# A change to a kernel

A Trainium2 kernel in raw Bass. Each change is traced through the code before it is run; then its result is given, and at the end why.

## The kernel

This version passes the check below. Parts that the changes do not touch are left out, as marked.

~~~python
from contextlib import ExitStack
import numpy as np
import concourse.bass as bass
from concourse import mybir
F32 = mybir.dt.float32
BF16 = mybir.dt.bfloat16
I32 = mybir.dt.int32
ALU = mybir.AluOpType
ACT = mybir.ActivationFunctionType
AX = mybir.AxisListType
P = 128
D = 128
S = 64
B = 16
NT = B * S // P
HD = 8
NP = 8
NQ = 4
FF = 512
NE = 8
SCALE = float(HD) ** -0.5
STAGES = 3
STEPS = STAGES * NT
RT_EXP = 12
LN_EPS = 1e-5
RMS_EPS = 1e-6
UP = 2 * FF + 2 * 4
NG = 26
NJ = 24
C_ID = 0
C_I2 = C_ID + P
C_MASK = C_I2 + S
C_COS = C_MASK + 512
C_SIN = C_COS + D
C_MA = C_SIN + D
C_M8 = C_MA + 2
C_IOTA = C_M8 + NQ
C_TRI = C_IOTA + P
C_J = C_TRI + P
C_K = C_J + NG
C_LT = C_K + NE
C_P = C_LT + NE * NE
C_T = C_P + 1
C_ORD = C_T + 2 * NT
C_END = C_ORD + NE
def decoder_kernel(nc, t_in, consts, out):
    ctx = ExitStack()
    with ctx:
        def sb(name, shape, dt=F32):
            return ctx.enter_context(nc.sbuf_tensor(name, shape, dt))
        def sem(name):
            return ctx.enter_context(nc.semaphore(name))
        score = ctx.enter_context(nc.psum_tensor("score", [P, 2, 512], F32))
        bank = [score[:, b, :] for b in range(2)] + [
            ctx.enter_context(nc.psum_tensor(f"bank{i}", [P, 512], F32)) for i in range(2, 8)]
# ... lines 56 to 59 left out
        cst = sb("cst", [P, C_END])
# ... lines 61 to 69 left out
        xg = early[:, :].rearrange("q a t e -> q (a t) e")
# ... lines 71 to 99 left out
        res = sb("res", [P, 2, D])
        stats = sb("stats", [P, 2, 6])
        mv = sb("mv", [P, 2, 2])
        rstd = sb("rstd", [P, 2, 5])
        half_neg = sb("half_neg", [P, 1])
        silu_first = sb("silu_first", [P, 1])
        all_in = sb("all_in", [P, 1])
        rope_a = sb("rope_a", [P, D])
        rope_b = sb("rope_b", [P, D])
        sq = sb("sq", [P, D])
        w_up = sb("w_up", [P, NE, UP])
        w_now = sb("w_now", [P, 2, UP])
        bt_raw = sb("bt_raw", [NE * 4, 2, P])
# ... lines 113 to 120 left out
        xm = sb("xm", [P, NT, D])
# ... lines 122 to 124 left out
        rv = sb("rv", [P, 8, NT])
# ... lines 126 to 140 left out
        slot_i = sb("slot_i", [P, 2, NT], I32)
        part_i = sb("part_i", [P, 2, 2 * NT], I32)
        part_f = sb("part_f", [P, 2, 2 * NT])
        lo_hot = sb("lo_hot", [P, 2 * NT, P], BF16)
        hi_hot = sb("hi_hot", [P, 2 * NT, NG])
        hi_p = sb("hi_p", [P, 2 * NT, NG], BF16)
        hi_t = sb("hi_t", [P, 2 * NT, NG], BF16)
        tok_i = sb("tok_i", [P, NG], I32)
        xs = sb("xs", [P, 2, P])
        xgt = sb("xgt", [P, 2, P])
        silu, ht = s_sb, pt_sb
        eo = sb("eo", [P, NJ, D])
        yg = sb("yg", [P, 2 * NT, D])
        acc = xr
        fstats = sb("fstats", [P, NT, 6])
        fmv = sb("fmv", [P, NT, 2])
        frstd = sb("frstd", [P, NT, 2])
        base = x2
        y_out = x1
        in_cst = sem("in_cst")
# ... lines 161 to 169 left out
        c_base = sem("c_base")
# ... lines 171 to 202 left out
        d_st = sem("d_st")
# ... lines 204 to 211 left out
        d_fmv = sem("d_fmv")
        g_feps = sem("g_feps")
        g_frs = sem("g_frs")
# ... lines 215 to 223 left out
        d_ex = sem("d_ex")
        d_xs = sem("d_xs")
        d_hot = sem("d_hot")
        d_tok = sem("d_tok")
        xm_out = sem("xm_out")
        y_zero = sem("y_zero")
        y_out_s = sem("y_out_s")
        g_all = sem("g_all")
        g_gather = sem("g_gather")
        g_yg = [sem(f"g_yg{t}") for t in range(NT)]
        pe_xgt = sem("pe_xgt")
        a_xgt = sem("a_xgt")
        pe_h = sem("pe_h")
        a_silu = sem("a_silu")
        d_hh = sem("d_hh")
        pe_bt = sem("pe_bt")
        a_bt = sem("a_bt")
        d_w = sem("d_w")
        pe_e = sem("pe_e")
        d_eo = sem("d_eo")
        d_fin = sem("d_fin")
        xm_d = nc.dram_tensor("xm_scratch", (NT * P, D), F32, kind="Internal").ap()
        y_d = nc.dram_tensor("y_scratch", (NJ * P, D), F32, kind="Internal").ap()
        block = ctx.enter_context(nc.Block())
        def rstd_sum(n):
            return mv[:, n % 2, 0:1]
        def cnt_rs(n):
            return n + 1 if n < NT else (NT + 2 * (n - NT + 1) if n < 2 * NT else 3 * NT + (n - 2 * NT + 1))
        @block.sync
        def _(sp):
            tiles = "(t c) s e -> (c s) t e"
            sp.dma_start(x_tok[:, :, :], t_in["x"].rearrange(tiles, c=2)).then_inc(in_x, 16)
            sp.dma_start(w_raw[:, :], t_in["L0_attn_W1"]).then_inc(in_w, 16)
            sp.dma_start(w_o[:, 0, :], t_in["L0_attn_W2"]).then_inc(in_w, 16)
            b1 = t_in["L0_attn_b1"].rearrange("(h c d) -> c h d", c=3, d=HD)
            for c in range(3):
                sp.dma_start(bias_col[:, 0, c:c + 1], b1[c].rearrange("h (d u) -> h d u", u=1)).then_inc(in_b, 16)
            for c, n in enumerate(("bq", "bk", "bv")):
                sp.dma_start(bias_col[:, 1, c:c + 1],
                             t_in["L0_xattn_" + n].rearrange("(d u) -> d u", u=1)).then_inc(in_b, 16)
            for r, n in ((bias_row[:, 0, :], "L0_attn_b2"), (bias_row[:, 1, :], "L0_xattn_bo"),
                         (w_norm[:, 0, :], "L0_ffn_norm1_w"), (w_norm[:, 1, :], "L0_ffn_norm2_w")):
                sp.dma_start(r, t_in[n].rearrange("(a e) -> a e", a=1).to_broadcast([P, D])).then_inc(in_w3rd, 16)
            sp.dma_start(w_q[:, 2, :], t_in["L0_ffn_Wq"]).then_inc(in_w3rd, 16)
            sp.dma_start(w_o[:, 2, :], t_in["L0_ffn_Wo"]).then_inc(in_w3rd, 16)
            sp.dma_start(wkv_raw[:, 0, :], t_in["L0_ffn_Wk"]).then_inc(in_w3rd, 16)
            sp.dma_start(wkv_raw[:, 1, :], t_in["L0_ffn_Wv"]).then_inc(in_w3rd, 16)
            sp.dma_start(b_raw[:, :], t_in["L0_ffn_b3"]).then_inc(in_w3rd, 16)
            sp.dma_start(c_tok[:, :, :], t_in["ctx_1024"].rearrange(tiles, c=2)).then_inc(in_ctx, 16)
            sp.dma_start(w_up[:, :, 0:FF], t_in["L0_ffn_W1"].rearrange("e d f -> d e f")).then_inc(in_moe, 16)
            sp.dma_start(w_up[:, :, FF:2 * FF], t_in["L0_ffn_W2"].rearrange("e d f -> d e f")).then_inc(in_moe, 16)
            for k, n in enumerate(("b1", "b2")):
                sp.dma_start(bt_raw[:, k, :], t_in["L0_ffn_" + n].rearrange("e (c f) -> (e c) f", f=P)).then_inc(in_moe, 16)
            for e in range(NE):
                sp.dma_start(w3[:, e, :, :],
                             t_in["L0_ffn_W3"][e].rearrange("(c f) d -> f c d", f=P)).then_inc(in_moe, 16)
            sp.dma_start(rw[:, :], t_in["L0_ffn_router_w"]).then_inc(in_moe, 16)
            sp.dma_start(rb[:, :], t_in["L0_ffn_router_b"].rearrange("(a e) -> a e", a=1)
                         .to_broadcast([P, NE])).then_inc(in_moe, 16)
            sp.wait_ge(c_bparts, 5)
            sp.wait_ge(c_row, 2)
            for k, part in enumerate((b_hi, b_mid, b_lo)):
                sp.dma_start(b_row[k:k + 1, :, :], part[:, :]).then_inc(in_brow, 16)
            sp.wait_ge(c_zero, 9)
            sp.dma_start(y_d.rearrange("(a q) e -> q a e", q=P), eo[:, :, :]).then_inc(y_zero, 16)
            for t in range(NT):
                sp.wait_ge(d_xm, t + 1)
                sp.dma_start(xm_d[t * P:(t + 1) * P, :], xm[:, t, :]).then_inc(xm_out, 16)
            sp.wait_ge(y_zero, 16)
            sp.wait_ge(d_ex, 1)
            last = sp.value_load(last_i[0:1, 0:1], min_val=NT - 1, max_val=NJ // 2 - 1)
            with sp.Fori(0, last + 1) as i:
                sp.wait_ge(d_eo, 2 * i + 2)
                sp.dma_start(y_d.rearrange("(a q) e -> q a e", q=P)[:, bass.ds(i * 2, 2), :],
                             eo[:, bass.ds(i * 2, 2), :]).then_inc(y_out_s, 16)
            for t in range(NT):
                sp.wait_ge(d_fin, t + 1)
                sp.dma_start(out.rearrange(tiles, c=2)[:, t, :], y_out[:, t, :]).then_inc(out_done, 16)
            sp.wait_ge(out_done, 16 * NT)
        MOE_LOADS = 16 * (2 + 2 + NE + 2)
        @block.gpsimd
        def _(pool):
            g = nc.gpsimd
            g.memset(half_neg[:, :], -0.5).then_inc(c_half, 1)
            pool.wait_ge(in_cst, 16)
            pool.wait_ge(in_b, 96)
            pool.wait_ge(c_zero, 8)
            for s in range(3):
                for a in range(2):
                    g.tensor_tensor(bias_qa[:, s, a:a + 1], bias_col[:, s, 0:1], mask_a[:, a:a + 1],
                                    ALU.mult).then_inc(c_bqa, 1)
            def first_residual():
                pool.wait_ge(in_x, 16)
                pool.wait_ge(d_vb, 2)
                g.tensor_tensor(res_b[:, 0, :, :], x_tok[:, :, :],
                                bias_row[:, 0:1, :].to_broadcast([P, NT, D]), ALU.add).then_inc(c_resb, 1)
            def late_setup(i):
                if i < 2:
                    r, c = ((rope_c, C_COS), (rope_s, C_SIN))[i]
                    g.tensor_tensor(r[:, :], cst[:, c:c + D], w_norm[:, 0, :], ALU.mult).then_inc(c_rope, 1)
                elif i < 4:
                    g.tensor_copy((w_k, w_v)[i - 2][:, 2, :].rearrange("e (g r d) -> e g r d", r=4, d=HD),
                                  wkv_raw[:, i - 2, :].rearrange("e (g u d) -> e g u d", u=1, d=HD)
                                  .to_broadcast([P, 4, 4, HD])).then_inc(c_wkv, 1)
                else:
                    if i > 4:
                        pool.wait_ge(c_bparts, i - 4)
                    part = (b_hi, b_mid, b_lo)[(i - 4) // 2]
                    if i % 2 == 0:
                        g.tensor_copy(part[:, :], b_raw[:, :]).then_inc(c_bparts, 1)
                    else:
                        g.tensor_tensor(b_raw[:, :], b_raw[:, :], part[:, :], ALU.subtract).then_inc(c_bparts, 1)
            def expand_keys(n):
                pool.wait_ge(a_k, n + 1)
                if n >= 3:
                    pool.wait_ge(pe_s, 2 * (n - 2))
                g.tensor_tensor(
                    k2[:, n % 3, :, :, :],
                    kt[:, n % 2, :].rearrange("c (b u k) -> c b u k", b=2, u=1).to_broadcast([P, 2, NQ, S]),
                    mask_p.rearrange("c (v p u) -> c v p u", v=1, u=1).to_broadcast([P, 2, NQ, S]),
                    ALU.mult).then_inc(g_k2, 1)
            links = [0]
            def link():
                links[0] += 1
                pool.wait_ge(g_rq, links[0])
            def row_scale(n):
                s, i = n // NT, n % 2
                r = rstd[:, i, :]
                if s < 2:
                    pool.wait_ge(d_mv, n + 1)
                    if n >= 2:
                        pool.wait_ge(a_x, n - 1)
                        if n - 2 >= NT:
                            pool.wait_ge(d_ra, 2 * (n - 2 - NT + 1))
                    g.tensor_scalar(r[:, 0:1], mv[:, i, 1:2], LN_EPS, None, ALU.add).then_inc(g_rq, 1)
                    link()
                    g.tensor_tensor(r[:, 1:2], r[:, 0:1], half_neg[:, :], ALU.pow).then_inc(g_rq, 1)
                    link()
                    g.tensor_scalar(r[:, 4:5], mv[:, i, 0:1], r[:, 1:2], -1.0, ALU.mult, ALU.mult).then_inc(g_rs, 1)
                    if s == 1:
                        pool.wait_ge(g_rs, cnt_rs(n) - 1)
                        g.tensor_tensor(r[:, 2:3], r[:, 1:2], r[:, 1:2], ALU.mult).then_inc(g_rq, 1)
                        link()
                        g.tensor_tensor(r[:, 2:3], r[:, 2:3], mv[:, i, 1:2], ALU.mult).then_inc(g_rq, 1)
                        link()
                        g.tensor_scalar(r[:, 2:3], r[:, 2:3], RMS_EPS, None, ALU.add).then_inc(g_rq, 1)
                        link()
                        g.tensor_tensor(r[:, 3:4], r[:, 2:3], half_neg[:, :], ALU.pow).then_inc(g_rs, 1)
                else:
                    pool.wait_ge(a_sq, n - 2 * NT + 1)
                    pool.wait_ge(d_ra, 2 * NT)
                    if n - 2 >= 2 * NT:
                        pool.wait_ge(d_xm, n - 2 - 2 * NT + 1)
                    g.tensor_scalar(r[:, 0:1], rstd_sum(n), 1.0 / D, RMS_EPS, ALU.mult, ALU.add).then_inc(g_rq, 1)
                    link()
                    g.tensor_tensor(r[:, 1:2], r[:, 0:1], half_neg[:, :], ALU.pow).then_inc(g_rs, 1)
            def rotate(n):
                t = n - NT
                if 0 <= t < NT:
                    pool.wait_ge(d_ra, 2 * (t + 1))
                    ra = rope_a[:, :].rearrange("q (h e) -> q h e", e=2)
                    rbb = rope_b[:, :].rearrange("q (h e) -> q h e", e=2)
                    half = D // 2
                    g.tensor_tensor(xr[:, t, 0:half], ra[:, :, 0], rbb[:, :, 1], ALU.subtract).then_inc(g_xr, 1)
                    g.tensor_tensor(xr[:, t, half:D], rbb[:, :, 0], ra[:, :, 1], ALU.add).then_inc(g_xr, 1)
            def add_bias(n):
                if n < NT:
                    pool.wait_ge(a_x, n + 1)
                    g.tensor_tensor(res_b[:, 1, n, :], x1[:, n, :], bias_row[:, 1, :], ALU.add).then_inc(c_resb, 1)
            def last_scale(a, b):
                pool.wait_ge(d_fmv, b)
                g.tensor_scalar(frstd[:, a:b, 0], fmv[:, a:b, 1], LN_EPS, None, ALU.add).then_inc(g_feps, 1)
                pool.wait_ge(g_feps, 1 if a == 0 else 2)
                g.tensor_tensor(frstd[:, a:b, 1], frstd[:, a:b, 0], half_neg[:, :].to_broadcast([P, b - a]),
                                ALU.pow).then_inc(g_frs, 1)
            expand_keys(0)
            expand_keys(1)
            first_residual()
            for it in range(STEPS + 3):
# ... lines 403 to 410 left out
                    late_setup(it - 3)
            for t in range(NT):
                pool.wait_ge(d_res, 2 * NT + t + 1)
                g.tensor_tensor(base[:, t, :], h3[:, t, :], x2[:, t, :], ALU.add).then_inc(c_base, 1)
            pool.wait_ge(xm_out, 16 * NT)
            pool.wait_ge(d_tok, 1)
            for j in range(NG):
                pool.indirect_dma_start(xg[:, j, :], None, xm_d[:, :],
                                        bass.IndirectOffsetOnAxis(ap=tok_i[:, j:j + 1], axis=0)).then_inc(g_gather, 16)
                if j % 2 == 1:
                    pool.wait_ge(g_gather, 16 * (j + 1))
            pool.wait_ge(d_ex, 1)
            last = pool.value_load(last_i[0:1, 0:1], min_val=NT - 1, max_val=NJ // 2 - 1)
            pool.wait_ge(y_out_s, last * 16 + 16)
            g.tensor_tensor(all_in[:, :], half_neg[:, :], half_neg[:, :], ALU.mult).then_inc(g_all, 1)
            pool.wait_ge(g_all, 1)
            for t in range(NT):
                for k in range(2):
                    pool.indirect_dma_start(yg[:, 2 * t + k, :], None, y_d[:, :],
                                            bass.IndirectOffsetOnAxis(ap=slot_i[:, k, t:t + 1], axis=0)).then_inc(g_yg[t], 16)
            last_scale(0, NT - 1)
            last_scale(NT - 1, NT)
        @block.tensor
        def _(pe):
            mm = nc.tensor.matmul
            def turn(o, i, idn):
                return mm(o, i, idn, start=True, stop=True, is_transpose=True)
            def turn_x(n):
                s, t = n // NT, n % NT
# ... lines 440 to 454 left out
            def project(n):
# ... lines 456 to 469 left out
                mm(ps_qkv[:, P:2 * P], w_k[:, s, :], kv, start=True, stop=True)
                mm(ps_v, kv, w_v[:, s, :], start=True, stop=True).then_inc(pe_qkv, 1)
            def scores(n):
                i = n % 3
# ... lines 474 to 488 left out
            def turn_p(n, b):
                m = 2 * n + b
                pe.wait_ge(d_s, n + 1)
                if m >= 2:
                    pe.wait_ge(a_pt, m - 1)
                for j in range(4):
                    k = turn(ps_pt[b][:, j * P:(j + 1) * P], s_sb[:, b, j * P:(j + 1) * P], ident)
                k.then_inc(pe_pt, 1)
# ... lines 497 to 516 left out
            def out_proj(n):
                s, i = n // NT, n % 2
                if n == 0:
                    pe.wait_ge(d_vb, 2)
                if n >= 1:
                    pe.wait_ge(d_res, n)
                pe.wait_ge(d_o, n + 1)
                mm(ps_y[:, 0:P], ot_sb[:, i, :], w_o[:, s, :], start=True, stop=True).then_inc(pe_y, 1)
            def value_bias():
                pe.wait_ge(in_b, 96)
                pe.wait_ge(in_w, 32)
                for s in range(2):
                    k = mm(ps_y[:, s * P:(s + 1) * P], bias_col[:, s, 2:3].to_broadcast([P, P]), w_o[:, s, :],
                           start=True, stop=True)
                k.then_inc(pe_vb, 1)
            def route_turn(h):
                for t in range(4 * h, 4 * h + 4):
                    pe.wait_ge(d_xm, t + 1)
                    k = turn(ps_pt[h][:, (t % 4) * P:(t % 4 + 1) * P], xm[:, t, :], ident)
                k.then_inc(pe_rt_turn, 1)
            def route_logits(h):
                pe.wait_ge(a_rt_copy, h + 1)
                pe.wait_ge(in_moe, MOE_LOADS)
                for t in range(4 * h, 4 * h + 4):
                    k = mm(ps_qkv[:, t * NE:(t + 1) * NE], xmt[:, t, :], rw[:, :], start=True, stop=True)
                k.then_inc(pe_lg, 1)
# ... lines 543 to 587 left out
            pe.wait_ge(d_hot, 2)
            for c in range(2 * NT):
                pe.wait_ge(d_hot, 3 + c)
                mm(ps_tok, lo_hot[:, c, :], hi_p[:, c, :], start=(c == 0), stop=False)
                k = mm(ps_tok, lo_hot[:, c, :], hi_t[:, c, :], start=False, stop=(c == 2 * NT - 1))
            k.then_inc(pe_tok, 1)
            ps_h1, ps_h2 = [bank[0], bank[2]], [bank[1], bank[3]]
            ps_e, ps_xgt = [bank[5], bank[6]], bank[7]
            def turn_slots():
                for u in range(2):
                    k = turn(ps_xgt[:, u * P:(u + 1) * P], xs[:, u, :], ident)
                k.then_inc(pe_xgt, 1)
            def up(u):
                for dst, o in ((ps_h1, 0), (ps_h2, FF)):
                    for c in range(4):
                        k = mm(dst[u][:, c * P:(c + 1) * P], w_now[:, u, o + c * P:o + (c + 1) * P], xgt[:, u, :],
                               start=True, stop=True)
                    k.then_inc(pe_h, 1)
            def down(u, e, done):
                dst = ps_e[u][:, 0:D]
                mm(dst, ones_bf[:, :], b_row[:, bass.ds(e, 1), :].rearrange("d a f -> d (a f)"),
                   start=True, stop=False)
                for c in range(4):
                    pe.wait_ge(d_hh, done + c + 1)
                    k = mm(dst, ht[:, u, c * P:(c + 1) * P], w3[:, bass.ds(e, 1), c, :].rearrange("d a f -> d (a f)"),
                           start=False, stop=(c == 3))
                k.then_inc(pe_e, 1)
            def experts_of(i):
                w = pe.value_load(quad_i[0:1, bass.ds(i, 1)], min_val=0, max_val=NE ** 4 - 1)
                return tuple(pe.snap((w >> 3 * k) & 7) for k in range(4))
# ... lines 618 to 635 left out
            with pe.Fori(0, last) as i:
                _, before_b, ea, _ = experts_of(i)
                pe.wait_ge(a_xgt, 2 * i + 3)
                pe.wait_ge(d_w, 2 * i + 3)
                pe.wait_ge(d_hh, 8 * i + 4)
                up(0)
                pe.wait_ge(d_eo, 2 * i + 1)
                down(1, before_b, 8 * i + 4)
                pe.wait_ge(d_xs, i + 3)
                pe.wait_ge(a_xgt, 2 * i + 4)
                turn_slots()
                pe.wait_ge(d_w, 2 * i + 4)
                up(1)
                down(0, ea, 8 * i + 8)
            _, _, _, eb = experts_of(last - 1)
            pe.wait_ge(d_eo, 2 * last)
            down(1, eb, 8 * last + 4)
        @block.scalar
        def _(act):
            A = nc.scalar.activation
            act.dma_start(cst[:, :], consts).then_inc(in_cst, 16)
            for c, n in enumerate(("wq", "wk", "wv", "wo")):
                act.dma_start(wx_raw[:, c, :], t_in["L0_xattn_" + n]).then_inc(in_wx, 16)
            def copy_xt(n):
                act.wait_ge(pe_xt, n + 1)
                if n >= 2:
                    act.wait_ge(pe_qkv, n - 1)
                w = 2 if n // NT == 1 else 1
                A(xt[:, n % 2, 0:w, :].rearrange("c x t -> c (x t)"), ps_xt[:, 0:w * P], ACT.Copy).then_inc(a_xt, 1)
# ... lines 665 to 677 left out
            def exponent(n, b):
                m = 2 * n + b
                act.wait_ge(pe_pt, m + 1)
                if n >= 1:
                    act.wait_ge(pe_o, n)
                A(pt_sb[:, b, :], ps_pt[b][:, :], ACT.Exp, scale=SCALE).then_inc(a_pt, 1)
# ... lines 684 to 697 left out
            def finish(n):
                s, t, i = n // NT, n % NT, n % 2
                act.wait_ge(g_rs, cnt_rs(n) - s)
                A((x1, x2)[s][:, t, :], res[:, i, :], ACT.Identity, bias=rstd[:, i, 4:5],
                  scale=rstd[:, i, 1:2]).then_inc(a_x, 1)
            def square(n):
                t = n - 2 * NT
                act.wait_ge(d_res, n + 1)
                if t >= 1:
                    act.wait_ge(a_sq, t)
                if t >= 2:
                    act.wait_ge(g_rs, cnt_rs(n - 2))
                A(sq[:, :], h3[:, t, :], ACT.Square, accum_out=mv[:, n % 2, 0:1]).then_inc(a_sq, 1)
# ... lines 711 to 737 left out
            act.wait_ge(d_rt, RT_EXP)
            A(rv[:, 3, :], rv[:, 2, :], ACT.Exp).then_inc(a_rt, 1)
            act.wait_ge(c_half, 1)
            A(silu_first[:, :], half_neg[:, :], ACT.Silu)
# ... lines 742 to 745 left out
            def copy_slots(u):
                A(xgt[:, u, :], bank[7][:, u * P:(u + 1) * P], ACT.Copy).then_inc(a_xgt, 1)
            def gate(u):
                for c in range(4):
                    k = A(silu[:, u, c * P:(c + 1) * P], ps_h1[u][:, c * P:(c + 1) * P], ACT.Silu,
                          bias=w_now[:, u, 2 * FF + c:2 * FF + c + 1])
                    k.then_inc(a_silu, 1)
# ... lines 753 to 779 left out
        def _(dve):
            v = nc.vector
            def row_max(n):
                dve.wait_ge(pe_s, 2 * (n + 1))
                if n >= 1:
                    dve.wait_ge(d_s, n)
                v.tensor_reduce(smax[:, :, :], score[:, :, :].rearrange("q b (p k) -> q b p k", k=S),
                                AX.X, ALU.max).then_inc(d_mx, 1)
            def minus_max(n):
                dve.wait_ge(d_mx, n + 1)
                if n >= 1:
                    dve.wait_ge(pe_pt, 2 * n)
                v.tensor_tensor(s_sb[:, :, :].rearrange("q b (p k) -> q (b p) k", k=S),
                                score[:, :, :].rearrange("q b (p k) -> q (b p) k", k=S),
                                smax[:, :, :].rearrange("q b (p u) -> q (b p) u", u=1).to_broadcast([P, 2 * NP, S]),
                                ALU.subtract).then_inc(d_s, 1)
            def norm_o(n):
                i = n % 2
                dve.wait_ge(pe_o, n + 1)
                if n >= 2:
                    dve.wait_ge(d_o, n - 1)
                v.reciprocal(rsum[:, i, :], ps_o[:, P:2 * P]).then_inc(d_rs, 1)
                dve.wait_ge(d_rs, n + 1)
                if n >= 2:
                    dve.wait_ge(pe_y, n - 1)
                v.tensor_tensor(ot_sb[:, i, :], ps_o[:, 0:P], rsum[:, i, :], ALU.mult).then_inc(d_o, 1)
            def fold_value_bias():
                dve.wait_ge(pe_vb, 1)
                dve.wait_ge(in_w3rd, 16 * 9)
                for s in range(2):
                    v.tensor_tensor(bias_row[:, s, :], ps_y[:, s * P:(s + 1) * P], bias_row[:, s, :],
                                    ALU.add).then_inc(d_vb, 1)
            def add_res(n):
                s, t, i = n // NT, n % NT, n % 2
                dve.wait_ge(pe_y, n + 1)
                if s < 2:
                    dve.wait_ge(c_resb, 1 if s == 0 else t + 2)
                    if n >= 2:
                        dve.wait_ge(a_x, n - 1)
                    v.tensor_tensor(res[:, i, :], ps_y[:, 0:P], res_b[:, s, t, :], ALU.add).then_inc(d_res, 1)
                    dve.wait_ge(d_res, n + 1)
                    v.bn_stats(stats[:, i, :], res[:, i, :]).then_inc(d_st, 1)
                    dve.wait_ge(d_st, n + 1)
                    if n >= 2:
                        dve.wait_ge(g_rs, cnt_rs(n - 2))
                    v.bn_aggr(mv[:, i, :], stats[:, i, :]).then_inc(d_mv, 1)
                else:
                    dve.wait_ge(a_x, NT + t + 1)
                    v.tensor_tensor(h3[:, t, :], ps_y[:, 0:P], x2[:, t, :], ALU.add).then_inc(d_res, 1)
            def rope(n):
                t, i = n - NT, n % 2
                if 0 <= t < NT:
# ... lines 832 to 837 left out
                    for r, w in ((rope_a, rope_c), (rope_b, rope_s)):
                        v.scalar_tensor_tensor(r[:, :], x2[:, t, :], rstd[:, i, 3:4], w[:, :],
                                               ALU.mult, ALU.mult).then_inc(d_ra, 1)
            def pre_norm(n):
                t, i = n - 2 * NT, n % 2
                if t >= 0:
                    dve.wait_ge(g_rs, cnt_rs(n))
                    v.scalar_tensor_tensor(xm[:, t, :], h3[:, t, :], rstd[:, i, 1:2], w_norm[:, 1, :],
                                           ALU.mult, ALU.mult).then_inc(d_xm, 1)
            v.memset(vbd[:, :, :, :, :], 0.0).then_inc(c_zero, 1)
            v.memset(ones_d[:, :, :], 0.0).then_inc(c_zero, 1)
# ... lines 849 to 857 left out
            v.memset(bias_col[:, 2, :], 0.0).then_inc(c_zero, 1)
            v.memset(eo[:, :, :], 0.0).then_inc(c_zero, 1)
            v.memset(all1_bf[:, :], 1.0).then_inc(c_hot, 1)
            dve.wait_ge(in_cst, 16)
            v.tensor_copy(same_q[:, :].rearrange("r (a q) -> r a q", a=2),
                          fold2.rearrange("r (u q) -> r u q", u=1).to_broadcast([P, 2, S])).then_inc(c_bf, 1)
            v.tensor_copy(mask_bf[:, :], cst[:, C_MASK:C_MASK + 512]).then_inc(c_bf, 1)
            v.tensor_copy(tri_bf[:, :], cst[:, C_TRI:C_TRI + P]).then_inc(c_hot, 1)
            v.tensor_copy(iota_bf[:, :], cst[:, C_IOTA:C_IOTA + P]).then_inc(c_hot, 1)
            dve.wait_ge(in_w, 32)
            wv = w_raw[:, :].rearrange("e (h c d) -> e c h d", c=3, d=HD)
# ... lines 869 to 882 left out
            chain = [0]
            def link(ins):
                chain[0] += 1
                ins.then_inc(d_rt, 1)
                dve.wait_ge(d_rt, chain[0])
            dve.wait_ge(pe_lg, 2)
            full = [P, NT, NE]
            lg = logit[:, :, :]
            def bc(ap):
                return ap.rearrange("q (t u) -> q t u", u=1).to_broadcast(full)
            dve.wait_ge(in_moe, MOE_LOADS)
            v.tensor_tensor(lg, ps_qkv[:, 0:NT * NE].rearrange("q (t e) -> q t e", e=NE),
                            rb[:, :].rearrange("q (u e) -> q u e", u=1).to_broadcast(full),
                            ALU.add).then_inc(d_lg, 1)
            dve.wait_ge(d_lg, 1)
            order = cst[:, C_ORD:C_ORD + NE].rearrange("q (u e) -> q u e", u=1).to_broadcast(full)
            def pick(src, vmax, one_hot):
                link(v.tensor_reduce(vmax, src, AX.X, ALU.max))
                link(v.tensor_tensor(rt[:, 0, :, :], src, bc(vmax), ALU.is_equal))
                link(v.tensor_tensor(rt[:, 1, :, :], rt[:, 0, :, :], order, ALU.mult))
                link(v.tensor_reduce(rv[:, 7, :], rt[:, 1, :, :], AX.X, ALU.max))
                link(v.tensor_tensor(one_hot, rt[:, 1, :, :], bc(rv[:, 7, :]), ALU.is_equal))
# ... lines 905 to 908 left out
            assert chain[0] == RT_EXP, chain
            v.tensor_tensor(sel[:, :, :], rt[:, 2, :, :], rt[:, 4, :, :], ALU.add).then_inc(d_sel, 1)
            dve.wait_ge(pe_rank, 1)
            pairs8 = [P, NE, NE]
            def rows(c, n):
                return cst[:, c:c + n].rearrange("q (u e) -> q u e", u=1)
# ... lines 915 to 935 left out
            link(v.tensor_tensor(hi_hot[:, :, :], rows(C_J, NG).to_broadcast(hot),
                                 part_f[:, 1, :].rearrange("q (c u) -> q c u", u=1).to_broadcast(hot), ALU.is_equal))
            v.tensor_scalar(hi_p[:, :, :], hi_hot[:, :, :], cst[:, C_P:C_P + 1], None, ALU.mult).then_inc(d_hot, 1)
            v.tensor_tensor(hi_t[:, :, :], hi_hot[:, :, :],
                            cst[:, C_T:C_T + 2 * NT].rearrange("q (c u) -> q c u", u=1).to_broadcast(hot),
                            ALU.mult).then_inc(d_hot, 1)
            dve.wait_ge(c_hot, 3)
            for c in range(2 * NT):
                v.tensor_scalar(lo_hot[:, c, :], iota_bf[:, :], part_f[:, 0, c:c + 1], None,
                                ALU.is_equal).then_inc(d_hot, 1)
            dve.wait_ge(pe_tok, 1)
            v.tensor_copy(tok_i[:, :], bank[7][:, 0:NG]).then_inc(d_tok, 1)
            ex = [1, NG, NE]
            link(v.tensor_tensor(ex_f[:, :, :], first[0:1, :].rearrange("q (u e) -> q u e", u=1).to_broadcast(ex),
# ... lines 950 to 959 left out
            link(v.scalar_tensor_tensor(last_i[:, 1:2], first[0:1, NE - 1:NE], -1.0, n_tiles[0:1, NE - 1:NE],
                                        ALU.add, ALU.add))
            v.tensor_scalar(last_i[:, 0:1], last_i[:, 1:2], 1, None, ALU.logical_shift_right).then_inc(d_ex, 1)
            dve.wait_ge(a_rt, 1)
            link(v.tensor_scalar(rv[:, 4, :], rv[:, 3, :], 1.0, None, ALU.add))
            link(v.reciprocal(rv[:, 5, :], rv[:, 4, :]))
            link(v.tensor_tensor(rv[:, 6, :], rv[:, 3, :], rv[:, 5, :], ALU.mult))
            ps_h2, ps_e = [bank[1], bank[3]], [bank[5], bank[6]]
            def take_slots(j):
                v.tensor_scalar(xs[:, :, :], xg[:, bass.ds(j, 2), :], 0.0, None, ALU.add).then_inc(d_xs, 1)
            def load_up(u, e):
                v.tensor_copy(w_now[:, u, :], w_up[:, bass.ds(e, 1), :].rearrange("d a f -> d (a f)")).then_inc(d_w, 1)
            def pair_of(i):
                w = dve.value_load(pair_i[0:1, bass.ds(i, 1)], min_val=0, max_val=NE ** 2 - 1)
                return dve.snap(w & 7), dve.snap((w >> 3) & 7)
            def hidden(u, done):
                for c in range(4):
                    dve.wait_ge(a_silu, done + c + 1)
                    v.scalar_tensor_tensor(ht[:, u, c * P:(c + 1) * P], ps_h2[u][:, c * P:(c + 1) * P],
                                           w_now[:, u, 2 * FF + 4 + c:2 * FF + 5 + c], silu[:, u, c * P:(c + 1) * P],
                                           ALU.add, ALU.mult).then_inc(d_hh, 1)
            def keep_out(u, j):
                v.tensor_scalar(eo[:, bass.ds(j, 1), :].rearrange("q a e -> q (a e)"), ps_e[u][:, 0:D],
                                0.0, None, ALU.add).then_inc(d_eo, 1)
            dve.wait_ge(in_moe, MOE_LOADS)
            dve.wait_ge(a_bt, 1)
            dve.wait_ge(d_ex, 1)
            ea, eb = pair_of(0)
            load_up(0, ea)
            load_up(1, eb)
            dve.wait_ge(g_gather, 32)
            take_slots(0)
            dve.wait_ge(g_gather, 64)
            dve.wait_ge(pe_xgt, 1)
            take_slots(2)
            ea, eb = pair_of(1)
            dve.wait_ge(pe_h, 2)
            hidden(0, 0)
            dve.wait_ge(d_hh, 4)
            load_up(0, ea)
            dve.wait_ge(pe_h, 4)
            hidden(1, 4)
            dve.wait_ge(d_hh, 8)
            load_up(1, eb)
            dve.wait_ge(y_zero, 16)
            last = dve.value_load(last_i[0:1, 0:1], min_val=NT - 1, max_val=NJ // 2 - 1)
            dve.wait_ge(pe_e, 1)
            keep_out(0, 0)
            with dve.Fori(0, last) as i:
                ea, eb = pair_of(i + 2)
                dve.wait_ge(g_gather, 32 * i + 96)
                dve.wait_ge(pe_xgt, i + 2)
                take_slots(2 * i + 4)
                dve.wait_ge(pe_h, 4 * i + 6)
                dve.wait_ge(pe_e, 2 * i + 1)
                hidden(0, 8 * i + 8)
                dve.wait_ge(pe_e, 2 * i + 2)
                keep_out(1, 2 * i + 1)
                dve.wait_ge(d_hh, 8 * i + 12)
                load_up(0, ea)
                dve.wait_ge(pe_h, 4 * i + 8)
                hidden(1, 8 * i + 12)
                dve.wait_ge(pe_e, 2 * i + 3)
                keep_out(0, 2 * i + 2)
                dve.wait_ge(d_hh, 8 * i + 16)
                load_up(1, eb)
            dve.wait_ge(pe_e, 2 * last + 2)
            keep_out(1, 2 * last + 1)
            fin = [2 * NT]
            def step(ins):
                fin[0] += 1
                ins.then_inc(d_st, 1)
                dve.wait_ge(d_st, fin[0])
            def normalise(t):
                dve.wait_ge(g_frs, 1 if t < NT - 1 else 2)
                v.tensor_scalar(y_out[:, t, :], acc[:, t, :], fmv[:, t, 0:1], frstd[:, t, 1:2],
                                ALU.subtract, ALU.mult).then_inc(d_fin, 1)
            dve.wait_ge(c_base, NT)
            for t in range(NT):
                if t == NT - 1:
                    for n in range(NT // 2):
                        normalise(n)
                dve.wait_ge(g_yg[t], 32)
                step(v.scalar_tensor_tensor(acc[:, t, :], yg[:, 2 * t, :], rv[:, 5, t:t + 1], base[:, t, :],
                                            ALU.mult, ALU.add))
                step(v.scalar_tensor_tensor(acc[:, t, :], yg[:, 2 * t + 1, :], rv[:, 6, t:t + 1], acc[:, t, :],
                                            ALU.mult, ALU.add))
                step(v.bn_stats(fstats[:, t, :], acc[:, t, :]))
                v.bn_aggr(fmv[:, t, :], fstats[:, t, :]).then_inc(d_fmv, 1)
            for n in range(NT // 2, NT):
                normalise(n)
def _consts():
    c = np.zeros((P, C_END), np.float32)
    r = np.arange(P)
    c[:, C_ID:C_ID + P] = np.eye(P)
    c[r, C_I2 + r % S] = 1
    q, k = r[:, None] % S, np.arange(512)[None, :] % S
    c[:, C_MASK:C_MASK + 512] = np.where(k <= q, 0.0, -1e30)
    half = P // 2
    theta = (np.float32(1.0) / np.float32(10000.0) ** (np.arange(half, dtype=np.float32) / np.float32(half)))
    ang = (r % S).astype(np.float32)[:, None] * theta[None, :].astype(np.float32)
    c[:, C_COS:C_COS + P] = np.repeat(np.cos(ang), 2, axis=1)
    c[:, C_SIN:C_SIN + P] = np.repeat(np.sin(ang), 2, axis=1)
    c[r, C_MA + (r // HD) % 2] = 1
    c[r, C_M8 + (r // (2 * HD)) % NQ] = 1
    c[:, C_IOTA:C_IOTA + P] = r
    c[:, C_TRI:C_TRI + P] = r[:, None] < r[None, :]
    c[:, C_J:C_J + NG] = np.arange(NG)
    c[:, C_K:C_K + NE] = P * np.arange(NE)
    e = np.arange(NE)
    c[:, C_LT:C_LT + NE * NE] = (e[None, :] < e[:, None]).ravel()
    c[:, C_P] = r
    c[:, C_T:C_T + 2 * NT] = P * (np.arange(2 * NT) % NT)
    c[:, C_ORD:C_ORD + NE] = NE - e
    return c
def kernel(**inputs):
    import concourse.bacc as bacc
    from concourse.bass_utils import run_bass_kernel_spmd
    nc = bacc.Bacc("TRN2", target_bir_lowering=False, num_devices=1)
    arrays, t_in = {}, {}
    for name, a in inputs.items():
        a = np.ascontiguousarray(a)
        arrays["in_" + name] = a
        t_in[name] = nc.dram_tensor("in_" + name, a.shape, mybir.dt.from_np(a.dtype), kind="ExternalInput").ap()
    arrays["in_consts"] = _consts()
    consts = nc.dram_tensor("in_consts", (P, C_END), F32, kind="ExternalInput").ap()
    out = nc.dram_tensor("out", (B, S, D), F32, kind="ExternalOutput").ap()
    decoder_kernel(nc, t_in, consts, out)
    r = run_bass_kernel_spmd(nc, [arrays], core_ids=[0])
    return r.results[0]["out"]
~~~

## The check

Each version is built for the chip and then run in the instruction-level simulator with its race detector on. The run must end, and the outputs must be finite and agree with the reference within bounds. A version can fail by a data race, a semaphore race, a deadlock, NaN or inf, wrong values, a read of memory that it has not written, or a refusal by the build. The simulator fills memory that was never written with NaN and refuses most reads of bytes that still belong to an earlier tile. The race detector takes semaphore waits and drains, with what follows from them, as order. Queue order serves between TensorE's matmuls and transposes, except in the row-tile case below; on another engine it does not order a compute instruction's write after an earlier compute instruction's read, whatever the distance. It also counts as data races, when nothing orders them, two engines on one PSUM bank and 32-partition quadrant, reads included; two matmuls from different row tiles of one tiling mode into one bank and quadrant; and two Pool instructions in which different Q7 cores both read or both write the same 16 partitions, the cores being counted from each operand's start partition. A wait on an engine's compute instruction covers its earlier compute instructions. Most reads of SBUF or PSUM bytes last written under another tensor's name are refused, padding included.

## Change 1, to the kernel above

~~~diff
--- before.py
+++ after.py
@@ -26,6 +26,8 @@
 RMS_EPS = 1e-6
 UP = 2 * FF + 2 * 4
 NG = 26
+SURE = NT - 1
+NE_KEPT = 2 * SURE - 1
 NJ = 24
 C_ID = 0
 C_I2 = C_ID + P
@@ -42,7 +44,9 @@
 C_P = C_LT + NE * NE
 C_T = C_P + 1
 C_ORD = C_T + 2 * NT
-C_END = C_ORD + NE
+C_U = C_ORD + NE
+C_END = C_U + 1
+SPARE = NT * P
 def decoder_kernel(nc, t_in, consts, out):
     ctx = ExitStack()
     with ctx:
@@ -146,11 +150,18 @@
         hi_p = sb("hi_p", [P, 2 * NT, NG], BF16)
         hi_t = sb("hi_t", [P, 2 * NT, NG], BF16)
         tok_i = sb("tok_i", [P, NG], I32)
+        spare = sb("spare", [P, NG])
+        row_now = sb("row_now", [P, 2], I32)
+        row_i = sb("row_i", [P, NG], I32)
+        gate_r = sb("gate_r", [P, 2, 2 * NT])
+        gate_p = sb("gate_p", [P, 3, 2 * NT], BF16)
+        hi_g = sb("hi_g", [P, 2 * NT, 3, NG], BF16)
+        g_slot = sb("g_slot", [P, NG])
         xs = sb("xs", [P, 2, P])
         xgt = sb("xgt", [P, 2, P])
         silu, ht = s_sb, pt_sb
-        eo = sb("eo", [P, NJ, D])
-        yg = sb("yg", [P, 2 * NT, D])
+        eo = sb("eo", [P, NE_KEPT, D])
+        eo_last = sb("eo_last", [P, 2, D])
         acc = xr
         fstats = sb("fstats", [P, NT, 6])
         fmv = sb("fmv", [P, NT, 2])
@@ -227,7 +238,11 @@
         d_tok = sem("d_tok")
         xm_out = sem("xm_out")
         y_zero = sem("y_zero")
-        y_out_s = sem("y_out_s")
+        g_sc = sem("g_sc")
+        d_gate = sem("d_gate")
+        d_gp = sem("d_gp")
+        pe_gate = sem("pe_gate")
+        d_row = sem("d_row")
         g_all = sem("g_all")
         g_gather = sem("g_gather")
         g_yg = [sem(f"g_yg{t}") for t in range(NT)]
@@ -242,8 +257,8 @@
         pe_e = sem("pe_e")
         d_eo = sem("d_eo")
         d_fin = sem("d_fin")
-        xm_d = nc.dram_tensor("xm_scratch", (NT * P, D), F32, kind="Internal").ap()
-        y_d = nc.dram_tensor("y_scratch", (NJ * P, D), F32, kind="Internal").ap()
+        xm_d = nc.dram_tensor("xm_scratch", (NT * P + 1, D), F32, kind="Internal").ap()
+        y_d = nc.dram_tensor("y_scratch", (SPARE + P, D), F32, kind="Internal").ap()
         block = ctx.enter_context(nc.Block())
         def rstd_sum(n):
             return mv[:, n % 2, 0:1]
@@ -285,17 +300,20 @@
             for k, part in enumerate((b_hi, b_mid, b_lo)):
                 sp.dma_start(b_row[k:k + 1, :, :], part[:, :]).then_inc(in_brow, 16)
             sp.wait_ge(c_zero, 9)
-            sp.dma_start(y_d.rearrange("(a q) e -> q a e", q=P), eo[:, :, :]).then_inc(y_zero, 16)
+            sp.dma_start(xm_d[0:1, :], eo[0:1, 0, :]).then_inc(y_zero, 16)
+            sp.dma_start(y_d[SPARE:SPARE + P, :], eo[:, 0, :]).then_inc(y_zero, 16)
             for t in range(NT):
                 sp.wait_ge(d_xm, t + 1)
-                sp.dma_start(xm_d[t * P:(t + 1) * P, :], xm[:, t, :]).then_inc(xm_out, 16)
-            sp.wait_ge(y_zero, 16)
+                sp.dma_start(xm_d[1 + t * P:1 + (t + 1) * P, :], xm[:, t, :]).then_inc(xm_out, 16)
+            sp.wait_ge(c_base, NT)
+            sp.dma_start(y_d[0:SPARE, :].rearrange("(t q) e -> q t e", q=P), base[:, :, :]).then_inc(y_zero, 16)
             sp.wait_ge(d_ex, 1)
             last = sp.value_load(last_i[0:1, 0:1], min_val=NT - 1, max_val=NJ // 2 - 1)
-            with sp.Fori(0, last + 1) as i:
-                sp.wait_ge(d_eo, 2 * i + 2)
-                sp.dma_start(y_d.rearrange("(a q) e -> q a e", q=P)[:, bass.ds(i * 2, 2), :],
-                             eo[:, bass.ds(i * 2, 2), :]).then_inc(y_out_s, 16)
+            y_row = y_d[0:SPARE, :].rearrange("(t q) e -> q t e", q=P)
+            sp.wait_ge(y_zero, 48)
+            sp.wait_ge(g_sc, last * 32 + 32)
+            for t in range(NT):
+                sp.dma_start(acc[:, t, :], y_row[:, t, :]).then_inc(g_yg[t], 16)
             for t in range(NT):
                 sp.wait_ge(d_fin, t + 1)
                 sp.dma_start(out.rearrange(tiles, c=2)[:, t, :], y_out[:, t, :]).then_inc(out_done, 16)
@@ -390,10 +408,10 @@
                 if n < NT:
                     pool.wait_ge(a_x, n + 1)
                     g.tensor_tensor(res_b[:, 1, n, :], x1[:, n, :], bias_row[:, 1, :], ALU.add).then_inc(c_resb, 1)
-            def last_scale(a, b):
+            def last_scale(k, a, b):
                 pool.wait_ge(d_fmv, b)
                 g.tensor_scalar(frstd[:, a:b, 0], fmv[:, a:b, 1], LN_EPS, None, ALU.add).then_inc(g_feps, 1)
-                pool.wait_ge(g_feps, 1 if a == 0 else 2)
+                pool.wait_ge(g_feps, k + 1)
                 g.tensor_tensor(frstd[:, a:b, 1], frstd[:, a:b, 0], half_neg[:, :].to_broadcast([P, b - a]),
                                 ALU.pow).then_inc(g_frs, 1)
             expand_keys(0)
@@ -414,22 +432,44 @@
                 g.tensor_tensor(base[:, t, :], h3[:, t, :], x2[:, t, :], ALU.add).then_inc(c_base, 1)
             pool.wait_ge(xm_out, 16 * NT)
             pool.wait_ge(d_tok, 1)
-            for j in range(NG):
-                pool.indirect_dma_start(xg[:, j, :], None, xm_d[:, :],
-                                        bass.IndirectOffsetOnAxis(ap=tok_i[:, j:j + 1], axis=0)).then_inc(g_gather, 16)
-                if j % 2 == 1:
-                    pool.wait_ge(g_gather, 16 * (j + 1))
+            def gather(i):
+                if i >= 1:
+                    pool.wait_ge(g_gather, 32 * i)
+                for j in (2 * i, 2 * i + 1):
+                    pool.indirect_dma_start(xg[:, j, :], None, xm_d[:, :],
+                                            bass.IndirectOffsetOnAxis(ap=tok_i[:, j:j + 1], axis=0)).then_inc(g_gather, 16)
+            def scatter(idx, src):
+                pool.indirect_dma_start(y_d[:, :], bass.IndirectOffsetOnAxis(ap=idx, axis=0), src, None,
+                                        compute_op=ALU.add).then_inc(g_sc, 16)
+            for i in range(4):
+                gather(i)
+            pool.wait_ge(d_row, 2)
+            pool.wait_ge(y_zero, 48)
+            for i in range(SURE):
+                gather(i + 4)
+                for u in range(2):
+                    j = 2 * i + u
+                    pool.wait_ge(d_eo, j + 1)
+                    if j >= 1:
+                        pool.wait_ge(g_sc, 16 * j)
+                    scatter(row_i[:, j:j + 1], eo[:, j, :] if j < NE_KEPT else eo_last[:, u, :])
+            for i in range(SURE + 4, NG // 2):
+                gather(i)
             pool.wait_ge(d_ex, 1)
             last = pool.value_load(last_i[0:1, 0:1], min_val=NT - 1, max_val=NJ // 2 - 1)
-            pool.wait_ge(y_out_s, last * 16 + 16)
-            g.tensor_tensor(all_in[:, :], half_neg[:, :], half_neg[:, :], ALU.mult).then_inc(g_all, 1)
-            pool.wait_ge(g_all, 1)
-            for t in range(NT):
-                for k in range(2):
-                    pool.indirect_dma_start(yg[:, 2 * t + k, :], None, y_d[:, :],
-                                            bass.IndirectOffsetOnAxis(ap=slot_i[:, k, t:t + 1], axis=0)).then_inc(g_yg[t], 16)
-            last_scale(0, NT - 1)
-            last_scale(NT - 1, NT)
+            def all_done():
+                g.tensor_tensor(all_in[:, :], half_neg[:, :], half_neg[:, :], ALU.mult).then_inc(g_all, 1)
+            all_done()
+            with pool.Fori(SURE, last + 1) as i:
+                for u in range(2):
+                    pool.wait_ge(g_sc, 32 * i + 16 * u)
+                    pool.wait_ge(g_all, 2 * i + u + 1 - 2 * SURE)
+                    pool.wait_ge(d_eo, 2 * i + 1 + u)
+                    all_done()
+                    pool.wait_ge(y_zero, 48)
+                    scatter(row_now[:, u:u + 1], eo_last[:, u, :])
+            for k in range(3):
+                last_scale(k, 3 * k, min(3 * k + 3, NT))
         @block.tensor
         def _(pe):
             mm = nc.tensor.matmul
@@ -591,6 +631,12 @@
                 mm(ps_tok, lo_hot[:, c, :], hi_p[:, c, :], start=(c == 0), stop=False)
                 k = mm(ps_tok, lo_hot[:, c, :], hi_t[:, c, :], start=False, stop=(c == 2 * NT - 1))
             k.then_inc(pe_tok, 1)
+            ps_gate = bank[6][:, 0:3 * NG]
+            pe.wait_ge(d_gp, 1)
+            for c in range(2 * NT):
+                k = mm(ps_gate, lo_hot[:, c, :], hi_g[:, c, :, :].rearrange("q r j -> q (r j)"),
+                       start=(c == 0), stop=(c == 2 * NT - 1))
+            k.then_inc(pe_gate, 1)
             ps_h1, ps_h2 = [bank[0], bank[2]], [bank[1], bank[3]]
             ps_e, ps_xgt = [bank[5], bank[6]], bank[7]
             def turn_slots():
@@ -640,6 +686,7 @@
                 pe.wait_ge(d_hh, 8 * i + 4)
                 up(0)
                 pe.wait_ge(d_eo, 2 * i + 1)
+                pe.wait_ge(d_gate, 1)
                 down(1, before_b, 8 * i + 4)
                 pe.wait_ge(d_xs, i + 3)
                 pe.wait_ge(a_xgt, 2 * i + 4)
@@ -964,6 +1011,25 @@
             link(v.tensor_scalar(rv[:, 4, :], rv[:, 3, :], 1.0, None, ALU.add))
             link(v.reciprocal(rv[:, 5, :], rv[:, 4, :]))
             link(v.tensor_tensor(rv[:, 6, :], rv[:, 3, :], rv[:, 5, :], ALU.mult))
+            gates = rv[:, 5:7, :].rearrange("q k t -> q (k t)")
+            link(v.tensor_copy(gate_p[:, 0, :], gates))
+            link(v.tensor_tensor(gate_r[:, 0, :], gates, gate_p[:, 0, :], ALU.subtract))
+            link(v.tensor_copy(gate_p[:, 1, :], gate_r[:, 0, :]))
+            link(v.tensor_tensor(gate_r[:, 1, :], gate_r[:, 0, :], gate_p[:, 1, :], ALU.subtract))
+            link(v.tensor_copy(gate_p[:, 2, :], gate_r[:, 1, :]))
+            part = [P, 2 * NT, 3, NG]
+            v.tensor_tensor(hi_g[:, :, :, :], hi_hot[:, :, :].rearrange("q c (u j) -> q c u j", u=1).to_broadcast(part),
+                            gate_p[:, :, :].rearrange("q r (c u) -> q c r u", u=1).to_broadcast(part),
+                            ALU.mult).then_inc(d_gp, 1)
+            def slot_gates():
+                dve.wait_ge(pe_gate, 1)
+                v.tensor_reduce(g_slot[:, :], bank[6][:, 0:3 * NG].rearrange("q (r j) -> q j r", r=3),
+                                AX.X, ALU.add).then_inc(d_gate, 1)
+            def slot_rows():
+                v.tensor_scalar(spare[:, :], tok_i[:, :], 0.0, cst[:, C_U:C_U + 1],
+                                ALU.is_equal, ALU.mult).then_inc(d_row, 1)
+                dve.wait_ge(d_row, 1)
+                v.scalar_tensor_tensor(row_i[:, :], tok_i[:, :], -1.0, spare[:, :], ALU.add, ALU.add).then_inc(d_row, 1)
             ps_h2, ps_e = [bank[1], bank[3]], [bank[5], bank[6]]
             def take_slots(j):
                 v.tensor_scalar(xs[:, :, :], xg[:, bass.ds(j, 2), :], 0.0, None, ALU.add).then_inc(d_xs, 1)
@@ -980,7 +1046,12 @@
                                            ALU.add, ALU.mult).then_inc(d_hh, 1)
             def keep_out(u, j):
                 v.tensor_scalar(eo[:, bass.ds(j, 1), :].rearrange("q a e -> q (a e)"), ps_e[u][:, 0:D],
-                                0.0, None, ALU.add).then_inc(d_eo, 1)
+                                g_slot[:, bass.ds(j, 1)], None, ALU.mult).then_inc(d_eo, 1)
+            def last_row(u, j):
+                v.tensor_copy(row_now[:, u:u + 1], row_i[:, bass.ds(j, 1)]).then_inc(d_row, 1)
+            def keep_last(u, j):
+                v.tensor_scalar(eo_last[:, u, :], ps_e[u][:, 0:D], g_slot[:, bass.ds(j, 1)], None,
+                                ALU.mult).then_inc(d_eo, 1)
             dve.wait_ge(in_moe, MOE_LOADS)
             dve.wait_ge(a_bt, 1)
             dve.wait_ge(d_ex, 1)
@@ -989,6 +1060,9 @@
             load_up(1, eb)
             dve.wait_ge(g_gather, 32)
             take_slots(0)
+            slot_rows()
+            slot_gates()
+            dve.wait_ge(d_gate, 1)
             dve.wait_ge(g_gather, 64)
             dve.wait_ge(pe_xgt, 1)
             take_slots(2)
@@ -1001,11 +1075,11 @@
             hidden(1, 4)
             dve.wait_ge(d_hh, 8)
             load_up(1, eb)
-            dve.wait_ge(y_zero, 16)
+            dve.wait_ge(y_zero, 48)
             last = dve.value_load(last_i[0:1, 0:1], min_val=NT - 1, max_val=NJ // 2 - 1)
             dve.wait_ge(pe_e, 1)
             keep_out(0, 0)
-            with dve.Fori(0, last) as i:
+            def turn_of(i, kept):
                 ea, eb = pair_of(i + 2)
                 dve.wait_ge(g_gather, 32 * i + 96)
                 dve.wait_ge(pe_xgt, i + 2)
@@ -1013,41 +1087,54 @@
                 dve.wait_ge(pe_h, 4 * i + 6)
                 dve.wait_ge(pe_e, 2 * i + 1)
                 hidden(0, 8 * i + 8)
+                if not kept:
+                    dve.wait_ge(g_sc, 32 * i)
+                    last_row(1, 2 * i + 1)
                 dve.wait_ge(pe_e, 2 * i + 2)
-                keep_out(1, 2 * i + 1)
+                if kept:
+                    keep_out(1, 2 * i + 1)
+                else:
+                    keep_last(1, 2 * i + 1)
                 dve.wait_ge(d_hh, 8 * i + 12)
                 load_up(0, ea)
                 dve.wait_ge(pe_h, 4 * i + 8)
                 hidden(1, 8 * i + 12)
+                if not kept:
+                    dve.wait_ge(g_sc, 32 * i + 16)
+                    last_row(0, 2 * i + 2)
                 dve.wait_ge(pe_e, 2 * i + 3)
-                keep_out(0, 2 * i + 2)
+                if kept:
+                    keep_out(0, 2 * i + 2)
+                else:
+                    keep_last(0, 2 * i + 2)
                 dve.wait_ge(d_hh, 8 * i + 16)
                 load_up(1, eb)
+            with dve.Fori(0, SURE - 1) as i:
+                turn_of(i, True)
+            with dve.Fori(SURE - 1, last) as i:
+                turn_of(i, False)
+            dve.wait_ge(g_sc, 32 * last)
+            last_row(1, 2 * last + 1)
             dve.wait_ge(pe_e, 2 * last + 2)
-            keep_out(1, 2 * last + 1)
-            fin = [2 * NT]
-            def step(ins):
-                fin[0] += 1
-                ins.then_inc(d_st, 1)
-                dve.wait_ge(d_st, fin[0])
+            keep_last(1, 2 * last + 1)
+            def spread(t):
+                dve.wait_ge(g_yg[t], 16)
+                v.bn_stats(fstats[:, t, :], acc[:, t, :]).then_inc(d_st, 1)
+            def mean_var(t):
+                dve.wait_ge(d_st, 2 * NT + t + 1)
+                v.bn_aggr(fmv[:, t, :], fstats[:, t, :]).then_inc(d_fmv, 1)
             def normalise(t):
-                dve.wait_ge(g_frs, 1 if t < NT - 1 else 2)
+                dve.wait_ge(g_frs, t // 3 + 1)
                 v.tensor_scalar(y_out[:, t, :], acc[:, t, :], fmv[:, t, 0:1], frstd[:, t, 1:2],
                                 ALU.subtract, ALU.mult).then_inc(d_fin, 1)
-            dve.wait_ge(c_base, NT)
-            for t in range(NT):
-                if t == NT - 1:
-                    for n in range(NT // 2):
-                        normalise(n)
-                dve.wait_ge(g_yg[t], 32)
-                step(v.scalar_tensor_tensor(acc[:, t, :], yg[:, 2 * t, :], rv[:, 5, t:t + 1], base[:, t, :],
-                                            ALU.mult, ALU.add))
-                step(v.scalar_tensor_tensor(acc[:, t, :], yg[:, 2 * t + 1, :], rv[:, 6, t:t + 1], acc[:, t, :],
-                                            ALU.mult, ALU.add))
-                step(v.bn_stats(fstats[:, t, :], acc[:, t, :]))
-                v.bn_aggr(fmv[:, t, :], fstats[:, t, :]).then_inc(d_fmv, 1)
-            for n in range(NT // 2, NT):
-                normalise(n)
+            for t in range(NT + 1):
+                if t < NT:
+                    spread(t)
+                if t >= 1:
+                    mean_var(t - 1)
+            normalise(0)
+            for t in range(1, NT):
+                normalise(t)
 def _consts():
     c = np.zeros((P, C_END), np.float32)
     r = np.arange(P)
@@ -1068,9 +1155,10 @@
     c[:, C_K:C_K + NE] = P * np.arange(NE)
     e = np.arange(NE)
     c[:, C_LT:C_LT + NE * NE] = (e[None, :] < e[:, None]).ravel()
-    c[:, C_P] = r
+    c[:, C_P] = 1 + r
     c[:, C_T:C_T + 2 * NT] = P * (np.arange(2 * NT) % NT)
     c[:, C_ORD:C_ORD + NE] = NE - e
+    c[:, C_U] = SPARE + 1 + r
     return c
 def kernel(**inputs):
     import concourse.bacc as bacc
~~~

### Trace

1. The diff, by hunk (NT = 8, NG = 26).
- SURE = 7, NE_KEPT = 13; new column C_U; SPARE = 1024.
- New SBUF tensors `spare`, `row_now`, `row_i`, `gate_r`, `gate_p`, `hi_g`, `g_slot`, `eo_last`; `eo` shrinks to 13 tiles; `yg` goes.
- `y_out_s` goes; `g_sc`, `d_gate`, `d_gp`, `pe_gate`, `d_row` come.
- `xm_d` has 1025 rows, `y_d` 1152.
- SP: three DMAs on `y_zero` (`xm_d` row 0, spare rows, `base`); `xm` rows shift by 1; `acc` is reloaded from `y_d` on `g_yg[t]`.
- `last_scale` takes k.
- Pool: gathers in pairs, accumulating scatters on `g_sc`, a Fori from 7.
- PE: `ps_gate` in bank 6, 78 columns; a `d_gate` wait in the loop.
- DVE: gate split, `slot_gates`, `slot_rows`, `keep_last`, `last_row`, two loops, new tail.
- Constants: C_P = 1 + r, C_U = 1025 + r.

2. Space. 9 net `eo` tiles and 16 `yg` tiles of 512 B leave; `hi_g` adds 16·78·2 = 2496 B and the rest is under 1 KiB. The total falls.

3. Indices. A filled slot gets tok = 1 + p + 128t, and 1..128 and 128t are exact in bf16. It reads `xm_d` row tok, which `xm_d[1 + t * P:...]` wrote; the largest is 1024, inside 1025 rows. `row_i` = tok − 1. An empty slot has tok = 0, so it reads row 0, and its `row_i` = −1 + 1025 + p = 1024..1151, distinct per partition. One tile belongs to one expert, so scatter indices are unique. Its gate is 0 and its input finite. `gates` is ordered (k t), which agrees with `C_T = P * (c % NT)`. The values hold.

4. `y_zero`. Three DMAs give 48. SP, Pool and DVE all wait for 48, the full count, so no partial value is used. The third DMA needs `c_base` = 8, which Pool increments before its gathers. The DVE wait stands before `keep_out(0, 0)`, so the reads of `eo[:, 0, :]` precede the overwrite.

5. Who orders `xm_d` row 0 before its first read?
- Writer: `sp.dma_start(xm_d[0:1, :], eo[0:1, 0, :]).then_inc(y_zero, 16)`.
- Readers: `for i in range(4): gather(i)`, slot tiles 0..7, source `xm_d[:, :]`.
- Waits before them: `d_res`, `xm_out` ≥ 128, `d_tok` ≥ 1, and `g_gather` ≥ 32, 64, 96.
- `pool.wait_ge(y_zero, 48)` stands after these four calls.
- `xm_out` counts only the eight later DMAs. SP issues those after `d_xm` waits and with no `y_zero` wait; its own `y_zero` wait comes later.
- `d_tok` comes from DVE, whose `y_zero` wait follows `take_slots(0)` and `take_slots(2)`.
- The Trainium skill, "DMA: Bandwidth & Descriptors", states that completion is not FIFO per issuing engine: a later DMA's semaphore says nothing of an earlier one, and a dependent DMA must wait on the first one's semaphore. The check also accepts only waits and drains here.
- Is row 0 read? 2048 assignments over 8 experts average two tiles each, so tiles 0..7 span several experts. They hold no empty slot only if the count of each expert that ends in them is an exact multiple of 128. The placement lines are partly left out, but `spare` exists for such slots.
The write of row 0 and the first eight gathers are unordered: a DRAM write against a read. Gathers 4..12 follow the wait for 48 and are safe.

6. `g_gather`. Pair i is issued after 32i, so each multiple of 32 names whole pairs. gather(0..3), then i + 4 = 4..10, then 11, 12: 26 tiles, 416. DVE turn i needs 32i + 96, pair i + 2. Pool issues pair i + 4 before it waits for `d_eo` ≥ 2i + 1. For last = 11, i = 10 needs 416, which is reached. No cycle.

7. `g_sc`. Scatter j waits for 16j: static j = 0..13, then the Fori with 32i + 16u (i = 7: 224, 240). The accumulating DMAs therefore run one at a time. The total is 2·last + 2 scatters, 32·last + 32, equal to SP's wait. `d_eo`: tile j is increment j + 1 (prologue j = 0, kept turns 1..12, then 13, 14, ...), matching `j + 1` and `2 * i + 1 + u`. `eo` indices stop at 12.

8. Reuse of `eo_last` and `row_now`.
- Turn i = 6: wait 192, write slot 1 (j = 13); wait 208, write slot 0 (j = 14). Both are first writes.
- Turn i = 7: wait 224 means scatters 0..13 are done before slot 1 takes j = 15; wait 240 covers scatter 14 before slot 0 takes j = 16.
- Final: 32·last covers scatter 2·last − 1.
- Pool's `d_eo` wait on `keep_last` covers the earlier `last_row`.
- Scatter 2i needs only `d_eo` 2i + 1, given in turn i − 1.
Each overwrite has its wait.

9. Same-engine reads on DVE. `slot_rows` reads `tok_i` after several `link` waits, and `spare` after `d_row` ≥ 1. `row_i` and `g_slot` are covered by `dve.wait_ge(d_gate, 1)`, whose increment is on the write of `g_slot`, an instruction later than the write of `row_i`. The gate split is linked at each step. Pool reads `row_i` after `d_row` ≥ 2, the second in-order increment.

10. Bank 6. PE writes `ps_gate` after `d_gp`, which covers all earlier DVE work; earlier users of bank 6 are left out. DVE reads after `pe_gate`. The first `down(1, ...)` follows `pe.wait_ge(d_gate, 1)`; last ≥ 7, so the loop runs. `d_gp` depends on `pe_tok` and `a_rt`, neither behind the new PE wait in the printed lines. 78 fp32 columns fit one bank, with `start` on c = 0 only.

11. `g_all`: one increment before the loop; i = 7 waits 1, then 2; i = 8 waits 3. Each write of `all_in` follows the previous one's increment.

12. Tail. SP writes `acc` after all scatters, and `spread(t)` waits `g_yg[t]` ≥ 16, one DMA each. `d_st` stands at 16 from `add_res`, so `mean_var(t)` waits 17 + t, its own `bn_stats`. `last_scale` runs (0,0,3), (1,3,6), (2,6,8); `g_frs` reaches 3, and t // 3 + 1 is at most 3. The removed `c_base` wait on DVE moved to SP with the read of `base`.

13. Legality. The accumulating indirect DMA is issued from GpSimd, as that feature requires. Each DVE instruction has at most one PSUM input. On a pointer scalar at a register offset (`g_slot[:, bass.ds(j, 1)]`) the Trainium skill does not say; it stays a small build risk.

14. Weighing. The counts, reuse waits and values close. One ordering does not: row 0 of `xm_d` against gathers 0..3 (step 5). The missing edge does not depend on the schedule, and it is met at the first gather with an empty slot, before any scatter. A refusal of the new operand forms would come earlier but no printed line supports it. The forecast is a data race on `xm_scratch` row 0.

Verdict before the run: it fails with a data race (chance of passing: 17 in 100).

### Result

The version passed the check. It also gave the right result on a Trainium2 chip.

## Why change 1 passed

A near version failed with a semaphore race:

~~~text
SemaphoreRace: DVE (I-4416) waits for semaphore $172 in_ya >= 16, which can be met by SP (I-128) (incremented it to 16) and also by SP (I-129) (incremented it to 32): on hardware the wait may pass after either.
~~~

From that version to this one (the hunks that bear on the fault; 9 others are left out):

~~~diff
--- before.py
+++ after.py
@@ -238,12 +239,10 @@
         xm_out = sem("xm_out")
         y_zero = sem("y_zero")
-        g_sc = [sem("g_sc_a"), sem("g_sc_b")]
-        in_ya = sem("in_ya")
+        g_sc = sem("g_sc")
         d_gate = sem("d_gate")
         d_gp = sem("d_gp")
         pe_gate = sem("pe_gate")
         d_row = sem("d_row")
-        g_row = sem("g_row")
-        d_sum = sem("d_sum")
+        g_all = sem("g_all")
         g_gather = sem("g_gather")
         g_yg = [sem(f"g_yg{t}") for t in range(NT)]
@@ -303,21 +302,17 @@
             sp.wait_ge(c_zero, 9)
             sp.dma_start(xm_d[0:1, :], eo[0:1, 0, :]).then_inc(y_zero, 16)
-            sp.dma_start(y_d[0][SPARE:SPARE + P, :], eo[:, 0, :]).then_inc(y_zero, 16)
-            sp.dma_start(y_d[1].rearrange("(a q) e -> q a e", q=P), eo[:, 0:NT + 1, :]).then_inc(y_zero, 16)
+            sp.dma_start(y_d[SPARE:SPARE + P, :], eo[:, 0, :]).then_inc(y_zero, 16)
             for t in range(NT):
                 sp.wait_ge(d_xm, t + 1)
                 sp.dma_start(xm_d[1 + t * P:1 + (t + 1) * P, :], xm[:, t, :]).then_inc(xm_out, 16)
             sp.wait_ge(c_base, NT)
-            sp.dma_start(y_d[0][0:SPARE, :].rearrange("(t q) e -> q t e", q=P), base[:, :, :]).then_inc(y_zero, 16)
+            sp.dma_start(y_d[0:SPARE, :].rearrange("(t q) e -> q t e", q=P), base[:, :, :]).then_inc(y_zero, 16)
             sp.wait_ge(d_ex, 1)
             last = sp.value_load(last_i[0:1, 0:1], min_val=NT - 1, max_val=NJ // 2 - 1)
-            y_row = [y[0:SPARE, :].rearrange("(t q) e -> q t e", q=P) for y in y_d]
-            sp.wait_ge(y_zero, 64)
-            sp.wait_ge(g_sc[0], last * 16 + 16)
-            for h in range(2):
-                sp.dma_start(yg[:, 4 * h:4 * h + 4, :], y_row[0][:, 4 * h:4 * h + 4, :]).then_inc(in_ya, 16)
-            sp.wait_ge(g_sc[1], last * 16 + 16)
+            y_row = y_d[0:SPARE, :].rearrange("(t q) e -> q t e", q=P)
+            sp.wait_ge(y_zero, 48)
+            sp.wait_ge(g_sc, last * 32 + 32)
             for t in range(NT):
-                sp.dma_start(yg[:, NT + t, :], y_row[1][:, t, :]).then_inc(g_yg[t], 16)
+                sp.dma_start(acc[:, t, :], y_row[:, t, :]).then_inc(g_yg[t], 16)
             for t in range(NT):
                 sp.wait_ge(d_fin, t + 1)
@@ -1098,25 +1100,24 @@
                 dve.wait_ge(pe_h, 4 * i + 8)
                 hidden(1, 8 * i + 12)
+                if not kept:
+                    dve.wait_ge(g_sc, 32 * i + 16)
+                    last_row(0, 2 * i + 2)
                 dve.wait_ge(pe_e, 2 * i + 3)
                 if kept:
                     keep_out(0, 2 * i + 2)
                 else:
-                    dve.wait_ge(g_sc[0], 16 * i + 16)
                     keep_last(0, 2 * i + 2)
                 dve.wait_ge(d_hh, 8 * i + 16)
                 load_up(1, eb)
-            with dve.Fori(0, NT - 1) as i:
+            with dve.Fori(0, SURE - 1) as i:
                 turn_of(i, True)
-            with dve.Fori(NT - 1, last) as i:
+            with dve.Fori(SURE - 1, last) as i:
                 turn_of(i, False)
+            dve.wait_ge(g_sc, 32 * last)
+            last_row(1, 2 * last + 1)
             dve.wait_ge(pe_e, 2 * last + 2)
-            dve.wait_ge(g_sc[1], 16 * last)
             keep_last(1, 2 * last + 1)
-            def add_up(t):
-                dve.wait_ge(in_ya, 16 * (t // 4 + 1))
+            def spread(t):
                 dve.wait_ge(g_yg[t], 16)
-                v.tensor_tensor(acc[:, t, :], yg[:, t, :], yg[:, NT + t, :], ALU.add).then_inc(d_sum, 1)
-            def spread(t):
-                dve.wait_ge(d_sum, t + 1)
                 v.bn_stats(fstats[:, t, :], acc[:, t, :]).then_inc(d_st, 1)
             def mean_var(t):
~~~

The riskiest reads are of the scratch tensors.

**Reload of `y_d`.** Each `sp.dma_start(acc[:, t, :], y_row[:, t, :])` has its own `g_yg[t]`, so `dve.wait_ge(g_yg[t], 16)` names one whole DMA. The near version put two loads (h = 0, 1) on `in_ya` with no wait between them, and `add_up` waited for `16 * (t // 4 + 1)`, which is 16 for t < 4. The message says either SP DMA (I-128, I-129) can meet that 16. The Trainium skill, "DMA: Bandwidth & Descriptors", gives the same rule: one semaphore per DMA in flight, because a later DMA's engines can fill the count.

**Row 0 of `xm_d`.** `gather(0)` to `gather(3)` precede `pool.wait_ge(y_zero, 48)`. The line that likely closes this is `pool.wait_ge(xm_out, 16 * NT)`. That page states that descriptors are consumed in ring order and that each DMA engine's increment lands only after that engine's earlier writes. SP issues the row-0 DMA first, and the eight `xm` stores span 128 partitions and so all 16 engines. The full 128 therefore implies that row 0 has landed. The check's text says that a wait on an engine's compute instruction covers its earlier compute instructions, but it does not say whether that holds for the DMAs an engine issues. No run isolates this edge, so the detector's exact reason is inferred.

The trace in hindsight. Step 5 went wrong: "a later DMA's semaphore says nothing of an earlier one". The skill page states that for a later DMA on one engine against an earlier one on 16. The step assumed it for every pair and never counted engines. The printed code shows the opposite case: `xm[:, t, :]` has 128 partitions, so 16 engines, issued on SP after `xm_d[0:1, :]` and waited on at the full count of 128.

"The check also accepts only waits and drains here" is true as far as it goes, but it did not weigh what follows from the `xm_out` wait. Step 14 then called the edge missing. Whether tiles 0..7 hold an empty slot rests on inputs and placement lines that are left out, so that part could not be settled. The counts in steps 2, 4, 6, 7, 8, 11 and 12 recount correctly, and step 12 closed the reload of `y_d` through `g_yg[t]`, the reload where the near version failed on `in_ya`.

To carry over. Before calling a DRAM write unordered because its own semaphore is waited on late, check whether the reader waits for the full count of a later 16-engine DMA issued from the same queue. For reloads in flight together, check that each wait names either a semaphore of one DMA or the full total, or leaves out only increments ordered after the wait or after the increments it counts.
